# Normalised lagged-convolution mixer with residual, then top-2 expert feed-forward

A Trainium2 kernel in raw Bass, and a series of changes to it. Each change is traced through the code, then its result is given.

The kernel normalises 16 channel blocks held in `XT`, splits them into high and low halves (`xs_hi`, `xs_lo`), and runs 26 `conv` steps on the PE array against weights staged in three rotating `wc` slots. Each finished output block is added to `XT` by the Vector engine (`add_conv`), stored by the sync queue, normalised again into `xnb` and transposed, so that `logit` can score 16 token tiles against 8 experts. `BATCHES` groups those tiles for the top-2 masks, running counts and one-hot rows, from which up to 39 expert tiles are gathered and passed through a SiLU-gated feed-forward. Every SBUF buffer shown has a fixed byte address, several being laid over buffers no longer in use. The engines run separate instruction streams ordered only by counting semaphores, with `then_next` as the wait of the Vector engine or of Pool on its own last instruction.

## The inputs

The reference program's inputs, by name, type and shape:

~~~text
x: float32 [4, 512, 16, 32]
L0_conv_w3: float32 [512, 1, 3]
L0_conv_w7: float32 [512, 1, 7]
L0_conv_w15: float32 [512, 1, 15]
L0_conv_w_mix: float32 [32, 96]
L0_ffn_gate_w: float32 [8, 512]
L0_ffn_w1: float32 [8, 512, 1024]
L0_ffn_w2: float32 [8, 1024, 512]
L0_ffn_w3: float32 [8, 512, 1024]
~~~

## The kernel

This version passes the check below. Parts that the changes do not touch are left out, as marked.

~~~python
from contextlib import ExitStack
import concourse.bass as bass
from concourse import mybir
F32 = mybir.dt.float32
F32R = mybir.dt.float32r
I32 = mybir.dt.int32
ALU = mybir.AluOpType
ACT = mybir.ActivationFunctionType
AX_X = mybir.AxisListType.X
P = 128
NB = 4
L = 512
NQ = L // P
D = 32
NBLK = 16
TAPS = (3, 7, 15)
NS = len(TAPS)
LAGS = tuple(NQ * -(-(k + NQ - 1) // NQ) for k in TAPS)
TAP_AT = tuple(NBLK * sum(LAGS[n + 1:]) for n in range(NS))
PAD = max(LAGS) // NQ - 1
WB = 3
WC = 2 * LAGS[1] * D + LAGS[2] * D
XB = 4
NT = NBLK
E = 8
TILES = NT * 2 + E - 1
SLOT_TILES = 2 * -(-(TILES + 2) // 2)
UNITS = 6
TOKENS = NT * P
EPS_C = 1e-6
EPS_T = 1e-5
LONG = 5
STEPS = NS * LONG + NBLK - LONG
ORDER = (0, 1, 5, 2, 6, 3, 7, 4) + tuple(range(8, NT))
BATCHES = ((0, 8), (8, 12), (12, NT))
KB = 1024
RAW = (0, 8 * KB)
W_AT = 16 * KB
XT_AT = W_AT + 128 * KB
F_AT = XT_AT + 32 * KB
K_AT = F_AT + 16 * KB
HI_SLOT = (0, 1, 2, 3, 4, 14)
LO_SLOT = (5, 6, 7, 8, 13, 15)
RAW_SLOT = (9, 10, 11, 12)
HALO = NB * (PAD + P) * 4
def last_step(p):
    return NS * p + NS - 1 if p < LONG else p + 2 * LONG
def post_step(n):
    p = ORDER[n]
    return NS * LONG + p if p < LONG else last_step(p) + 1
def posts(t):
    return [n for n in range(NT) if post_step(n) == t]
def ended(t):
    return [p for p in range(NBLK) if last_step(p) == t]
def parts(t):
    if t < NS * LONG:
        order, head = (2 - t % NS,), NBLK - 1 - t // NS
    else:
        order, head = range(NS), NBLK - 1 - (t - 2 * LONG)
    return [(*divmod(NS * head + j, NBLK), j) for j in order]
def moment_bank(n):
    return 7 if n < BATCHES[0][1] and n % 2 else 4
def logit_bank(n):
    return 6 if BATCHES[1][0] <= n < BATCHES[1][1] else 5
def columns(t):
    return sum(LAGS[n] * D for n, _, _ in parts(t))
def metaformer(nc, xt, taps_d, mix_d, gate_d, units, out):
    with ExitStack() as ctx:
        def at(name, byte, shape, dt=F32):
            with ExitStack() as s:
                if byte:
                    s.enter_context(nc.sbuf_tensor(f"under_{name}", [P, byte // 4], F32))
                return s.enter_context(nc.sbuf_tensor(name, shape, dt))
        def sem(name):
            return ctx.enter_context(nc.semaphore(name))
        xn_dram = nc.dram_tensor("xn_rows", [TOKENS, L], F32, kind="Internal").ap()
        rows_of = [out[P * n:P * n + P, :].rearrange("(b d) (q i) -> (d q) b i", b=NB, q=NQ) for n in range(NT)]
        xn_of = [xn_dram[P * n:P * n + P, :].rearrange("(b d) (q i) -> (d q) b i", b=NB, q=NQ) for n in range(NT)]
        xs_hi = at("xs_hi", W_AT, [P, NBLK, NB, PAD + P], F32R)
# ... lines 80 to 82 left out
        mixT = at("mixT", small_at + 2560, [P, NS, D])
        xs = [at(f"xs{n}", small_at + 2944 + 2 * KB * n, [P, NB, P]) for n in range(2)]
        wc_at = W_AT + 40 * KB + NBLK * HALO
        wc = [at(f"wc{n}", wc_at + 4 * WC * n, [P, WC]) for n in range(WB)]
        wc_hi = [at(f"wc_hi{n}", wc_at + 4 * WC * (WB + n), [P, WC], F32R) for n in range(WB)]
        wc_lo = [at(f"wc_lo{n}", wc_at + 4 * WC * (2 * WB + n), [P, WC], F32R) for n in range(WB)]
        xnT = [at(f"xnT{n}", wc_at + 12 * WC * WB + 2 * KB * n, [P, NQ, P]) for n in range(2)]
        w_raw = ([at(f"w_raw{k}", RAW[k], [P, 4, 512]) for k in range(2)]
                 + [at(f"w_raw{2 + k}", W_AT + 8 * KB * s, [P, 4, 512]) for k, s in enumerate(RAW_SLOT)])
        w_hi = [at(f"w_hi{k}", W_AT + 8 * KB * s, [P, 4, 512], F32R) for k, s in enumerate(HI_SLOT)]
        w_lo = [at(f"w_lo{k}", W_AT + 8 * KB * s, [P, 4, 512], F32R) for k, s in enumerate(LO_SLOT)]
        hot_gate = at("hot_gate", RAW[0], [P, 2 * NT, 2, SLOT_TILES], F32R)
        XT = [at(f"XT{r}", XT_AT + 2 * KB * r, [P, NB, P]) for r in range(NBLK)]
        row_hot = at("row_hot", XT_AT, [P, 2 * NT, P], F32R)
        hot = at("hot", XT_AT + 16 * KB, [P, 2 * NT, SLOT_TILES])
        hot_token = at("hot_token", XT_AT + 22016, [P, 2 * NT, SLOT_TILES], F32R)
        xg = at("xg", XT_AT + 28160, [P, NQ, P])
        y = at("y", XT_AT + 30208, [P, L])
        hT_hi = at("hT_hi", F_AT, [P, 2, 4, P], F32R)
        hT_lo = at("hT_lo", F_AT + 4 * KB, [P, 2, 4, P], F32R)
        xT_hi = at("xT_hi", F_AT + 8 * KB, [P, NQ, P], F32R)
        xT_lo = at("xT_lo", F_AT + 10 * KB, [P, NQ, P], F32R)
        h = at("h", F_AT + 12 * KB, [P, 2, 512])
        xnb = [at(f"xnb{n}", F_AT + 2 * KB * n, [P, NB, P]) for n in range(XB)]
        h_at = F_AT + 12 * KB
        over = at("over", h_at, [P, E, 16])
        upto = at("upto", h_at + 512, [P, E, E])
        passed = at("passed", h_at + 768, [P, SLOT_TILES, E])
        te = at("te", h_at + 2112, [P, 3, SLOT_TILES])
        number, empty = (at(s, h_at + 2624 + 192 * n, [P, SLOT_TILES]) for n, s in enumerate(("number", "empty")))
        tile_f = at("tile_f", h_at + 3008, [P, 2 * NT])
        cursor = [K_AT]
        def keep(name, shape, dt=F32):
            size = 4
            for n in shape[1:]:
                size *= n
            t = at(name, cursor[0], shape, dt)
            cursor[0] += -(-size // 32) * 32
            return t
        ident, below, ones, iota, sumq = (keep(n, [P, P]) for n in ("ident", "below", "ones", "iota", "sumq"))
        maskq = keep("maskq", [P, NQ])
        eps = keep("eps", [P, 2])
        thresholds = keep("thresholds", [P, 16])
        rank8 = keep("rank8", [P, E])
# ... lines 127 to 149 left out
        rank = keep("rank", [P, 2 * NT])
        rank_i = keep("rank_i", [P, 3, 2 * NT], I32)
        rank_f = keep("rank_f", [P, 2, 2 * NT])
        soft = keep("soft", [P, 3, NT])
        pk, gate = (keep(n, [P, NT, 2]) for n in ("pk", "gate"))
        gate_hi = keep("gate_hi", [P, 2 * NT], F32R)
        gate_lo = keep("gate_lo", [P, 2 * NT])
        bn6 = [keep(f"bn6_{n}", [P, NB, 6]) for n in range(4)]
        spread = [keep(f"spread{n}", [P, NB, NQ, 6]) for n in range(4)]
        mv = [keep(f"mv{n}", [P, NB, 2]) for n in range(6)]
        rs = [keep(f"rs{n}", [P, NB]) for n in range(6)]
        nb = [keep(f"nb{n}", [P, NB]) for n in range(6)]
        B = [ctx.enter_context(nc.psum_tensor(f"bank{n}", [P, 512], F32)) for n in range(8)]
        x_in = [sem(f"x_in{r}") for r in range(NBLK)]
        taps_in = [sem(f"taps_in{n}") for n in range(2)]
        mix_in, gate_in = sem("mix_in"), sem("gate_in")
        consts, pool_step, dve_step, mask_made = sem("consts"), sem("pool_step"), sem("dve_step"), sem("mask_made")
        pads = sem("pads")
        x_spread, x_hop, x_var, x_sd, x_scale = (sem("x_spread"), sem("x_hop"), sem("x_var"), sem("x_sd"),
                                                 sem("x_scale"))
        x_norm, x_hi_out, x_lo_out = sem("x_norm"), sem("x_hi_out"), sem("x_lo_out")
        wc_ready, wc_hi_out, wc_lo_out = sem("wc_ready"), sem("wc_hi_out"), sem("wc_lo_out")
        step_ps, resid = sem("step_ps"), sem("resid")
        t_spread, t_hop, t_var, t_sd, t_scale = (sem("t_spread"), sem("t_hop"), sem("t_var"), sem("t_sd"),
                                                 sem("t_scale"))
        xn_ready = sem("xn_ready")
        xn_st = [sem(f"xn_st{n}") for n in range(XB)]
        acc_st = [sem(f"acc_st{n}") for n in range(4)]
        spare_st = sem("spare_st")
# ... lines 179 to 193 left out
        CONSTS = 8
        def high_half(eng, e, k):
            eng.wait_ge(raw_in[k], (e + 1) * 16)
            eng.activation(w_hi[k][:], w_raw[k][:], ACT.Copy).then_inc(hi_ready[k], 1)
        def low_half(eng, e, k):
            eng.wait_ge(hi_ready[k], e + 1)
            eng.tensor_tensor(w_lo[k][:], w_raw[k][:], w_hi[k][:], ALU.subtract).then_inc(lo_ready[k], 1)
        block = ctx.enter_context(nc.Block())
        @block.sync
        def _(sp):
            for r in range(NBLK):
                sp.dma_start(XT[r][:], xt[:, r, :, :]).then_inc(x_in[r], 16)
            def load_unit(e, k):
                sp.dma_start(w_raw[k][:], units[bass.ds(e, 1), k, :, :].rearrange("e p (c n) -> p (e c) n", c=4)
                             ).then_inc(raw_in[k], 16)
            for k in range(2):
                load_unit(0, k)
            def store_sum(p):
                sp.wait_ge(resid, p + 1)
                sp.dma_start(rows_of[ORDER.index(p)], XT[p][:]).then_inc(acc_st[p % 4], 16)
# ... lines 214 to 216 left out
            for t in range(NS * LONG, STEPS + 2):
                for p in ended(t - 1):
                    store_sum(p)
                for n in posts(t - 1):
                    sp.wait_ge(xn_ready, n + 1)
                    sp.dma_start(xn_of[n], xnb[n % XB][:]).then_inc(xn_st[n % XB], 16)
            sp.wait_ge(step_ps, STEPS)
            sp.wait_ge(wc_lo_out, STEPS)
            for k in range(2, UNITS):
                load_unit(0, k)
# ... lines 227 to 236 left out
        def _(pool):
            steps = [0]
            def then_next(ins):
                steps[0] += 1
                ins.then_inc(pool_step, 1)
                pool.wait_ge(pool_step, steps[0])
# ... lines 243 to 286 left out
            def gather(index):
                pool.indirect_dma_start(
                    out=xg[:].rearrange("p q i -> p (q i)"), out_offset=None, in_=xn_dram,
                    in_offset=bass.IndirectOffsetOnAxis(ap=index, axis=0)).then_inc(xg_in, 16)
            def pool_tile(t, t1, t2, following):
                last = pool.value_load(tile_last[0:1, bass.ds(t, 1)], min_val=0, max_val=1)
                def next_expert(k):
                    with pool.If_ne(last.val, 0):
                        low_half(pool, following, k)
# ... lines 296 to 298 left out
                pool.tensor_copy(gather_at[:], src_i[:, bass.ds(t2, 1)]).then_inc(gather_index, 1)
                pool.wait_ge(xn_st[XB - 1], 16 * NT // XB)
                pool.wait_ge(gather_index, t2)
                gather(gather_at[:, 0:1])
# ... lines 303 to 310 left out
            for n in range(XB):
                pool.wait_ge(xn_st[n], 16 * NT // XB)
            for n in range(4):
                pool.wait_ge(acc_st[n], 16 * NBLK // 4)
# ... lines 315 to 328 left out
        def _(act):
# ... lines 330 to 334 left out
            def wc_high(t):
                cols = slice(0, columns(t))
                act.wait_ge(wc_ready, t + 1)
                if t >= WB:
                    act.wait_ge(step_ps, t - WB + 1)
                act.activation(wc_hi[t % WB][:, cols], wc[t % WB][:, cols], ACT.Copy).then_inc(wc_hi_out, 1)
            def x_deviation(r):
                act.wait_ge(x_var, r + 1)
                act.wait_ge(consts, 1)
                act.activation(rs[4 + r % 2][:], mv[4 + r % 2][:, :, 1], ACT.Sqrt, bias=eps[:, 0:1], scale=1.0).then_inc(x_sd, 1)
            def x_normal(r):
                act.wait_ge(x_scale, r + 1)
                if r >= 2:
                    act.wait_ge(x_lo_out, r - 1)
                for b in range(NB):
                    ins = act.activation(xs[r % 2][:, b, :], XT[r][:, b, :], ACT.Identity,
                                         bias=nb[4 + r % 2][:, b:b + 1], scale=rs[4 + r % 2][:, b:b + 1])
                ins.then_inc(x_norm, 1)
                act.wait_ge(x_norm, r + 1)
                act.wait_ge(pads, 1)
                act.activation(xs_hi[:, r, :, PAD:], xs[r % 2][:], ACT.Copy).then_inc(x_hi_out, 1)
            def token_turned(n):
                act.wait_ge(xnT_ps, n + 1)
                if n >= 2:
                    act.wait_ge(logit_ps, n - 1)
                act.activation(xnT[n % 2][:].rearrange("p q (b d) -> p b d q", d=D),
                               B[2 + n % 2][:].rearrange("p (b d q) -> p b d q", d=D, q=NQ),
                               ACT.Copy).then_inc(xnT_out, 1)
            def deviation(n):
                act.wait_ge(t_var, n + 1)
                act.activation(rs[n % 4][:], mv[n % 4][:, :, 1], ACT.Sqrt, bias=eps[:, 1:2], scale=1.0).then_inc(t_sd, 1)
            def normal(n):
                act.wait_ge(t_scale, n + 1)
                if n >= XB:
                    act.wait_ge(xn_st[n % XB], 16 * (n // XB))
                    act.wait_ge(xnT_ps, n - XB + 1)
                for b in range(NB):
                    ins = act.activation(xnb[n % XB][:, b, :], XT[ORDER[n]][:, b, :], ACT.Identity,
                                         bias=nb[n % 4][:, b:b + 1], scale=rs[n % 4][:, b:b + 1])
                ins.then_inc(xn_ready, 1)
            wc_high(0)
            x_deviation(0)
            x_normal(0)
            wc_high(1)
            for t in range(STEPS + 3):
                if t + 1 < NBLK:
                    x_deviation(t + 1)
                    x_normal(t + 1)
                for n in posts(t - 2):
                    token_turned(n)
                for n in posts(t - 1):
                    deviation(n)
                for n in posts(t - 1):
                    normal(n)
                if t + 2 < STEPS:
                    wc_high(t + 2)
                for k, freed in ((0, 22), (1, 24)):
                    if t == freed + 1:
                        act.wait_ge(step_ps, freed)
                        high_half(act, 0, k)
            for k in range(2, UNITS):
                high_half(act, 0, k)
            act.wait_ge(ex_in, 1)
            act.activation(ex[:], ex[:], ACT.Exp).then_inc(ex_out, 1)
            act.wait_ge(xg_ps, 1)
            act.activation(xT_hi[:], B[6][:].rearrange("p (q i) -> p q i", i=P), ACT.Copy).then_inc(xT_hi_out, 1)
            def act_tile(t, following):
                last = act.value_load(tile_last[0:1, bass.ds(t, 1)], min_val=0, max_val=1)
                def next_expert(*ks):
                    with act.If_ne(last.val, 0):
                        for k in ks:
                            act.wait_ge(unit_done, t * UNITS + (k + 1))
                            high_half(act, following, k)
                def silu(j):
                    act.wait_ge(unit_done, t * UNITS + (2 * j + 1))
                    act.activation(h[:, j, :], B[2 * j][:], ACT.Silu).then_inc(silu_out, 1)
                def hi(j):
                    act.wait_ge(hT_ps, t * 2 + (j + 1))
                    act.activation(hT_hi[:, j, :, :], B[4 + j][:].rearrange("p (c n) -> p c n", n=P),
                                   ACT.Copy).then_inc(hT_hi_out, 1)
                silu(0)
                next_expert(0, 1)
# ... lines 417 to 420 left out
                act.activation(xT_hi[:], B[6][:].rearrange("p (q i) -> p q i", i=P),
                               ACT.Copy).then_inc(xT_hi_out, 1)
                hi(1)
                next_expert(3, 4)
                act.wait_ge(unit_done, t * UNITS + UNITS)
                if isinstance(t, int):
                    act.wait_ge(gate_ready, 1)
                else:
                    act.wait_ge(y_st, t * 16)
                act.activation(y[:].rearrange("p (q i) -> p q i", i=P), B[7][:].rearrange("p (i q) -> p q i", q=NQ),
                               ACT.Copy, scale=slot_gate[:, bass.ds(t, 1)]).then_inc(y_out, 1)
                next_expert(5)
            act.wait_ge(tables_ready, 1)
# ... lines 434 to 440 left out
        def _(pe):
            def x_moments(r):
                pe.wait_ge(x_spread, r + 1)
                pe.matmul(B[6 + r % 2][:, 0:NB * NQ * 6], sumq[:], spread[r % 2][:].rearrange("p b q s -> p (b q s)"),
                          start=True, stop=True).then_inc(x_hop, 1)
            def t_moments(n):
                pe.wait_ge(t_spread, n + 1)
                pe.matmul(B[moment_bank(n)][:, 0:NB * NQ * 6], sumq[:],
                          spread[2 + n % 2][:].rearrange("p b q s -> p (b q s)"),
                          start=True, stop=True).then_inc(t_hop, 1)
            def conv(t, between):
# ... lines 452 to 459 left out
                for m, (n, blk, _) in enumerate(parts(t)):
# ... lines 461 to 463 left out
                    for a in range(count):
                        cols, at_x = slice(at_col, at_col + P), slice(PAD - a, PAD - a + P)
                        first = opens and m == 0 and a == 0
                        final = closes and m == len(parts(t)) - 1 and a == count - 1
                        pe.matmul(out_bank, wc_hi[t % WB][:, cols], xs_hi[:, r, :, at_x], start=first, stop=False)
                        pe.matmul(out_bank, wc_hi[t % WB][:, cols], xs_lo[:, r, :, at_x], start=False, stop=False)
                        ins = pe.matmul(out_bank, wc_lo[t % WB][:, cols], xs_hi[:, r, :, at_x], start=False, stop=final)
                        at_col += P
                ins.then_inc(step_ps, 1)
            def turn(n):
                pe.wait_ge(xn_ready, n + 1)
                if n >= 2:
                    pe.wait_ge(xnT_out, n - 1)
                for b in range(NB):
                    ins = pe.transpose(B[2 + n % 2][:, P * b:P * b + P], xnb[n % XB][:, b, :], ident[:])
                ins.then_inc(xnT_ps, 1)
            def logit(n):
                pe.wait_ge(xnT_out, n + 1)
                for q in range(NQ):
                    ins = pe.matmul(B[logit_bank(n)][:, E * n:E * n + E], xnT[n % 2][:, q, :], gateT[:, q, :],
                                    start=(q == 0), stop=(q == NQ - 1))
                ins.then_inc(logit_ps, 1)
            def count(g):
                pe.wait_ge(mask_ready, g + 1)
                first, stop = BATCHES[g]
                for at_col, weights in ((0, below), (P, ones)):
                    for j in range(2):
                        ins = pe.matmul(B[7][:, at_col + E * first:at_col + E * stop], weights[:],
                                        masks[:, first:stop, j, :], start=(j == 0), stop=(j == 1))
                ins.then_inc(count_ps, 1)
            pe.wait_ge(consts, 3)
            x_moments(0)
            x_moments(1)
            pe.wait_ge(pads, 2)
            for t in range(STEPS + 3):
                if t == NS * LONG:
                    pe.wait_ge(consts, CONSTS)
                    pe.wait_ge(gate_in, 16)
                if t + 2 < NBLK:
                    x_moments(t + 2)
                for n in posts(t - 3):
                    logit(n)
                for n in posts(t - 1):
                    t_moments(n)
                for g, (_, stop) in enumerate(BATCHES):
                    if t == post_step(stop - 1) + 4:
                        count(g)
                def turns():
                    for n in posts(t - 2):
                        turn(n)
                if t >= STEPS or len(parts(t)) == 1:
                    turns()
                if t < STEPS:
                    conv(t, turns)
            logit(NT - 1)
            count(len(BATCHES) - 1)
            for a in range(2 * NT):
                if a % NT == 0:
# ... lines 522 to 525 left out
            def slot_weights():
                pe.wait_ge(gates_hot, 1)
                for a in range(2 * NT):
                    ins = pe.matmul(B[5][:, 0:2 * SLOT_TILES], row_hot[:, a, :],
                                    hot_gate[:, a, :, :].rearrange("p v t -> p (v t)"),
                                    start=(a == 0), stop=(a == 2 * NT - 1))
                ins.then_inc(gate_ps, 1)
            def turn_tokens(n):
                pe.wait_ge(xg_in, n * 16)
                for q in range(NQ):
                    ins = pe.transpose(B[6][:, P * q:P * q + P], xg[:, q, :], ident[:])
                ins.then_inc(xg_ps, 1)
            def product(bank, stat_hi, stat_lo, k, c, start, stop):
                hi, lo = w_hi[k][:, c, :], w_lo[k][:, c, :]
                pe.matmul(B[bank][:], stat_hi, hi, start=start, stop=False)
                pe.matmul(B[bank][:], stat_hi, lo, start=False, stop=False)
                return pe.matmul(B[bank][:], stat_lo, hi, start=False, stop=stop)
            def pe_tile(t, split):
                def up(k):
                    pe.wait_ge(lo_ready[k], split)
                    for c in range(4):
                        ins = product(k, xT_hi[:, c, :], xT_lo[:, c, :], k, c, c == 0, c == 3)
                    ins.then_inc(unit_done, 1)
                def turn_h(j):
                    pe.wait_ge(h_out, t * 2 + (j + 1))
                    for c in range(4):
                        ins = pe.transpose(B[4 + j][:, P * c:P * c + P], h[:, j, P * c:P * c + P], ident[:])
                    ins.then_inc(hT_ps, 1)
                def down(j, chunks):
                    for c in chunks:
                        ins = product(7, hT_hi[:, j, c, :], hT_lo[:, j, c, :], 4 + j, c,
                                      j == 0 and c == 0, j == 1 and c == 3)
                    return ins
# ... lines 559 to 585 left out
        def _(dve):
            steps = [0]
            def then_next(ins):
                steps[0] += 1
                ins.then_inc(dve_step, 1)
                dve.wait_ge(dve_step, steps[0])
            def spread_moments(rows, slot):
                for b in range(NB):
                    ins = dve.bn_stats(bn6[slot][:, b, :], rows[:, b, :])
                then_next(ins)
                shape = [P, NB, NQ, 6]
                return dve.tensor_tensor(spread[slot][:], bn6[slot][:].unsqueeze(2).broadcast_to(shape),
                                         maskq[:].unsqueeze(1).unsqueeze(3).broadcast_to(shape), ALU.mult)
            def join_moments(bank, out_slot):
                for b in range(NB):
                    ins = dve.bn_aggr(mv[out_slot][:, b, :], B[bank][:, NQ * 6 * b:NQ * 6 * (b + 1)])
                return ins
            def scale_of(slot):
                then_next(dve.reciprocal(rs[slot][:], rs[slot][:]))
                return dve.scalar_tensor_tensor(out=nb[slot][:], in0=mv[slot][:, :, 0], scalar=-1.0, in1=rs[slot][:],
                                                op0=ALU.mult, op1=ALU.mult)
            def x_stats(r):
                dve.wait_ge(x_in[r], 16)
                if r >= 2:
                    dve.wait_ge(x_hop, r - 1)
                spread_moments(XT[r], r % 2).then_inc(x_spread, 1)
            def x_join(r):
                dve.wait_ge(x_hop, r + 1)
                join_moments(6 + r % 2, 4 + r % 2).then_inc(x_var, 1)
            def x_scales(r):
                dve.wait_ge(x_sd, r + 1)
                scale_of(4 + r % 2).then_inc(x_scale, 1)
            def x_low(r):
                dve.wait_ge(x_hi_out, r + 1)
                dve.wait_ge(pads, 2)
                dve.tensor_tensor(xs_lo[:, r, :, PAD:], xs[r % 2][:], xs_hi[:, r, :, PAD:], ALU.subtract).then_inc(x_lo_out, 1)
            def wc_low(t):
                cols = slice(0, columns(t))
                dve.wait_ge(wc_hi_out, t + 1)
                dve.tensor_tensor(wc_lo[t % WB][:, cols], wc[t % WB][:, cols], wc_hi[t % WB][:, cols],
                                  ALU.subtract).then_inc(wc_lo_out, 1)
            def add_conv(p):
                dve.wait_ge(step_ps, last_step(p) + 1)
                ins = dve.tensor_tensor(XT[p][:], B[p % 2][:].rearrange("p (b i) -> p b i", i=P), XT[p][:], ALU.add)
                ins.then_inc(resid, 1)
            def t_stats(n):
                dve.wait_ge(resid, ORDER[n] + 1)
                if n >= 2:
                    dve.wait_ge(t_hop, n - 1)
                spread_moments(XT[ORDER[n]], 2 + n % 2).then_inc(t_spread, 1)
            def t_join(n):
                dve.wait_ge(t_hop, n + 1)
                join_moments(moment_bank(n), n % 4).then_inc(t_var, 1)
            def t_scales(n):
                dve.wait_ge(t_sd, n + 1)
                scale_of(n % 4).then_inc(t_scale, 1)
            def pick_first(values, biggest, mask):
                shape = [P, values.shape[1], E]
                chosen, number = sel[:, 0:shape[1], :], pick[:, 0:shape[1]]
                ranks = rank8[:].unsqueeze(1).broadcast_to(shape)
                then_next(dve.tensor_tensor(chosen, values, biggest.unsqueeze(2).broadcast_to(shape), ALU.is_equal))
                then_next(dve.tensor_tensor(chosen, chosen, ranks, ALU.mult))
                then_next(dve.tensor_reduce(number, chosen, AX_X, ALU.max))
                return dve.tensor_tensor(mask, ranks, number.unsqueeze(2).broadcast_to(shape), ALU.is_equal)
            def mask_batch(g):
                first, stop = BATCHES[g]
                tiles, n = slice(first, stop), stop - first
                lg, top = logits[:, tiles, :], top1[:, tiles]
                dve.wait_ge(logit_ps, stop)
                then_next(dve.tensor_copy(lg, B[logit_bank(first)][:, E * first:E * stop].rearrange("p (t e) -> p t e", e=E)))
                then_next(dve.tensor_reduce(top, lg, AX_X, ALU.max))
                then_next(pick_first(lg, top, masks[:, tiles, 0, :]))
                then_next(dve.scalar_tensor_tensor(out=rest[:, 0:n, :], in0=masks[:, tiles, 0, :], scalar=-3.0e38, in1=lg,
                                                   op0=ALU.mult, op1=ALU.add))
                then_next(dve.tensor_reduce(top2[:, 0:n], rest[:, 0:n, :], AX_X, ALU.max))
                pick_first(rest[:, 0:n, :], top2[:, 0:n], masks[:, tiles, 1, :]).then_inc(mask_ready, 1)
            def rank_batch(g):
                first, stop = BATCHES[g]
                tiles, pairs, n = slice(first, stop), slice(2 * first, 2 * stop), stop - first
                dve.wait_ge(count_ps, g + 1)
                then_next(dve.tensor_copy(counts[:, :, tiles, :], B[7][:, 0:2 * P].rearrange(
                    "p (v t e) -> p v t e", v=2, e=E)[:, :, tiles, :]))
                for m in range(first, stop):
                    then_next(dve.tensor_tensor(running[:, m + 1, :], running[:, m, :], counts[:, 1, m, :], ALU.add))
                then_next(dve.tensor_tensor(base[:, tiles, :], counts[:, 0, tiles, :], running[:, tiles, :], ALU.add))
                shape = [P, n, 2, E]
                then_next(dve.tensor_tensor(picked[:, tiles, :, :], masks[:, tiles, :, :],
                                            base[:, tiles, :].unsqueeze(2).broadcast_to(shape), ALU.mult))
                then_next(dve.tensor_reduce(rank[:, pairs], picked[:, tiles, :, :].rearrange("p t j e -> p (t j) e"),
                                            AX_X, ALU.add))
                then_next(dve.tensor_copy(rank_i[:, 2, pairs], rank[:, pairs]))
                dve.tensor_scalar(rank_i[:, 0, pairs], rank_i[:, 2, pairs], 7, None, ALU.arith_shift_right)
                then_next(dve.tensor_scalar(rank_i[:, 1, pairs], rank_i[:, 2, pairs], P - 1, None, ALU.bitwise_and))
                then_next(dve.tensor_copy(rank_f[:, :, pairs], rank_i[:, 0:2, pairs]))
            def hot_rows(g):
                first, stop = BATCHES[g]
                pairs, n = slice(2 * first, 2 * stop), 2 * (stop - first)
                for p in range(first // 2, stop // 2):
                    dve.wait_ge(acc_st[p % 4], 16 * (p // 4 + 1))
                dve.wait_ge(spare_st, 16)
                return dve.tensor_tensor(row_hot[:, pairs, :], iota[:].unsqueeze(1).broadcast_to([P, n, P]),
                                         rank_f[:, 1, pairs].unsqueeze(2).broadcast_to([P, n, P]), ALU.is_equal)
            dve.wait_ge(consts, 2)
            then_next(dve.tensor_reduce(maskq[:], ident[:].rearrange("p (d q) -> p q d", q=NQ), AX_X, ALU.add))
            dve.memset(running[:, 0, :], 0.0)
            x_stats(0)
            x_stats(1)
# ... lines 693 to 703 left out
                        add_conv(p)
            x_low(NBLK - 1)
            wc_low(NS * LONG)
            dve.wait_ge(consts, CONSTS)
            then_next(dve.tensor_tensor(earlier[:], rank8[:].unsqueeze(1).broadcast_to([P, E, E]),
                                        rank8[:].unsqueeze(2).broadcast_to([P, E, E]), ALU.is_gt))
            for t in range(NS * LONG, STEPS + 2):
                for p in ended(t - 1):
                    add_conv(p)
                for n in posts(t - 1):
                    t_join(n)
                for n in posts(t):
                    t_stats(n)
                for n in posts(t - 1):
                    t_scales(n)
                if t + 1 < STEPS:
                    wc_low(t + 1)
                for g, (_, stop) in enumerate(BATCHES[:-1]):
                    if t == post_step(stop - 1) + 3:
                        mask_batch(g)
                    if t == post_step(stop - 1) + 4:
                        rank_batch(g)
                        hot_rows(g)
                if t == 24:
                    low_half(dve, 0, 0)
            mask_batch(len(BATCHES) - 1)
            rank_batch(len(BATCHES) - 1)
            hot_rows(len(BATCHES) - 1)
            cnt = running[:, NT, :]
            then_next(dve.tensor_tensor(over[:], cnt.unsqueeze(2).broadcast_to([P, E, 16]),
                                        thresholds[:].unsqueeze(1).broadcast_to([P, E, 16]), ALU.is_gt))
            then_next(dve.tensor_reduce(ntile[:], over[:], AX_X, ALU.add))
            then_next(dve.tensor_scalar(ntile[:], ntile[:], 1.0, None, ALU.max))
            then_next(dve.tensor_tensor(upto[:], earlier[:], ntile[:].unsqueeze(1).broadcast_to([P, E, E]), ALU.mult))
            then_next(dve.tensor_reduce(start_t[:], upto[:], AX_X, ALU.add))
            then_next(dve.tensor_tensor(picked[:], masks[:], start_t[:].unsqueeze(1).unsqueeze(1)
                                        .broadcast_to([P, NT, 2, E]), ALU.mult))
            then_next(dve.tensor_reduce(tile_f[:], picked[:].rearrange("p t j e -> p (t j) e"), AX_X, ALU.add))
            then_next(dve.tensor_tensor(tile_f[:], tile_f[:], rank_f[:, 0, :], ALU.add))
            for p in range(8, NBLK):
                dve.wait_ge(acc_st[p % 4], 16 * (p // 4 + 1))
            for k in range(2):
                tiles, pairs = slice(8 * k, 8 * k + 8), slice(NT * k, NT * k + NT)
                shape = [P, NT, SLOT_TILES]
                then_next(dve.tensor_tensor(hot[:, pairs, :], iota[:, 0:SLOT_TILES].unsqueeze(1).broadcast_to(shape),
                                            tile_f[:, pairs].unsqueeze(2).broadcast_to(shape), ALU.is_equal))
                shape = [P, NT // 2, 2, SLOT_TILES]
                dve.tensor_tensor(hot_token[:, pairs, :].rearrange("p (t j) s -> p t j s", j=2),
                                  hot[:, pairs, :].rearrange("p (t j) s -> p t j s", j=2),
                                  tokid[:, tiles].unsqueeze(2).unsqueeze(3).broadcast_to(shape),
                                  ALU.mult).then_inc(slots_hot, 1)
            then_next(dve.tensor_tensor(end[:], start_t[:], ntile[:], ALU.add))
            then_next(dve.tensor_tensor(passed[0:1], iota[0:1, 0:SLOT_TILES].unsqueeze(2).broadcast_to([1, SLOT_TILES, E]),
                                        end[0:1, :].unsqueeze(1).broadcast_to([1, SLOT_TILES, E]), ALU.is_ge))
            expert, live, following = (te[0:1, k, :] for k in range(3))
            then_next(dve.tensor_reduce(expert, passed[0:1], AX_X, ALU.add))
            low_half(dve, 0, 1)
            dve.wait_ge(slot_ps, 1)
            dve.tensor_scalar(src_i[:], B[7][:, 0:SLOT_TILES], 1.0, 0.0, ALU.subtract, ALU.max).then_inc(src_ready, 1)
            dve.tensor_copy(number[:], B[7][:, 0:SLOT_TILES])
            dve.tensor_scalar(live, expert, float(E), None, ALU.is_lt)
# ... lines 765 to 773 left out
            def xT_rest(n):
                dve.wait_ge(xT_hi_out, n)
                dve.tensor_tensor(xT_lo[:], B[6][:].rearrange("p (q i) -> p q i", i=P), xT_hi[:],
                                  ALU.subtract).then_inc(xT_lo_out, 1)
# ... lines 778 to 798 left out
            def dve_tile(t, following):
                last = dve.value_load(tile_last[0:1, bass.ds(t, 1)], min_val=0, max_val=1)
                def next_expert(*ks):
                    with dve.If_ne(last.val, 0):
                        for k in ks:
                            low_half(dve, following, k)
                def gate_up(j):
                    dve.wait_ge(silu_out, t * 2 + (j + 1))
                    dve.wait_ge(unit_done, t * UNITS + (2 * j + 2))
                    dve.tensor_tensor(h[:, j, :], B[2 * j + 1][:], h[:, j, :], ALU.mult).then_inc(h_out, 1)
                def rest_of_hT(j):
                    dve.wait_ge(hT_hi_out, t * 2 + (j + 1))
                    dve.tensor_tensor(hT_lo[:, j, :, :], B[4 + j][:].rearrange("p (c n) -> p c n", n=P),
                                      hT_hi[:, j, :, :], ALU.subtract).then_inc(hT_lo_out, 1)
# ... lines 813 to 822 left out
            then_next(dve.tensor_copy(slot_gate[:], B[5][:, SLOT_TILES:2 * SLOT_TILES]))
            dve.tensor_tensor(slot_gate[:], slot_gate[:], B[5][:, 0:SLOT_TILES], ALU.add).then_inc(gate_ready, 1)
            dve_tile(0, 1)
            with dve.Fori(1, TILES) as t:
# ... lines 827 to 830 left out
def kernel(**inputs):
# ... lines 832 to 835 left out
    def unit(k):
        if k < 4:
            w = _np.asarray(inputs[("L0_ffn_w1", "L0_ffn_w3")[k % 2]])
            half = w[:, :, 512 * (k // 2):512 * (k // 2) + 512]
            return half.reshape(E, P, NQ * 512)
        half = _np.asarray(inputs["L0_ffn_w2"])[:, 512 * (k - 4):512 * (k - 4) + 512, :]
        return half.reshape(E, NQ, P, 512).transpose(0, 2, 1, 3).reshape(E, P, NQ * 512)
    def lagged(n, name):
        w, k = _np.asarray(inputs[name])[:, 0, :].reshape(NBLK, D, -1).transpose(1, 0, 2), TAPS[n]
        out = _np.zeros((D, NQ, NBLK, LAGS[n]), w.dtype)
        for p in range(NQ):
            out[:, p, :, p:p + k] = w[:, :, ::-1]
        return out.reshape(P, NBLK * LAGS[n])
# ... lines 849 to 858 left out
    for name, value in laid.items():
        a = _np.ascontiguousarray(value)
        arrays[f"in_{name}"] = a
        args.append(nc.dram_tensor(f"in_{name}", a.shape, _mybir.dt.from_np(a.dtype), kind="ExternalInput").ap())
    args.append(nc.dram_tensor("out_x", (TOKENS + P, L), F32, kind="ExternalOutput").ap())
# ... lines 864 to 871 left out
~~~

## The check

Each version is built for the chip and then run in the instruction-level simulator with its race detector on. The run must end, and the outputs must be finite and agree with the reference within bounds. A version can fail by a data race (a PSUM bank conflict among them), a semaphore race, a deadlock, NaN or inf, wrong values, a read of memory that it has not written, or a refusal by the build. The simulator fills memory that was never written with NaN and refuses most reads of bytes that still belong to an earlier tile.

## Change 1, to the kernel above

~~~diff
--- before.py
+++ after.py
@@ -32,7 +32,7 @@
 LONG = 5
 STEPS = NS * LONG + NBLK - LONG
 ORDER = (0, 1, 5, 2, 6, 3, 7, 4) + tuple(range(8, NT))
-BATCHES = ((0, 8), (8, 12), (12, NT))
+BATCHES = ((0, 8), (8, 11), (11, NT))
 KB = 1024
 RAW = (0, 8 * KB)
 W_AT = 16 * KB
@@ -357,9 +357,7 @@
                 act.wait_ge(xnT_ps, n + 1)
                 if n >= 2:
                     act.wait_ge(logit_ps, n - 1)
-                act.activation(xnT[n % 2][:].rearrange("p q (b d) -> p b d q", d=D),
-                               B[2 + n % 2][:].rearrange("p (b d q) -> p b d q", d=D, q=NQ),
-                               ACT.Copy).then_inc(xnT_out, 1)
+                act.activation(xnT[n % 2][:].rearrange("p q i -> p (q i)"), B[2 + n % 2][:], ACT.Copy).then_inc(xnT_out, 1)
             def deviation(n):
                 act.wait_ge(t_var, n + 1)
                 act.activation(rs[n % 4][:], mv[n % 4][:, :, 1], ACT.Sqrt, bias=eps[:, 1:2], scale=1.0).then_inc(t_sd, 1)
@@ -388,11 +386,10 @@
                     normal(n)
                 if t + 2 < STEPS:
                     wc_high(t + 2)
-                for k, freed in ((0, 22), (1, 24)):
-                    if t == freed + 1:
-                        act.wait_ge(step_ps, freed)
-                        high_half(act, 0, k)
-            for k in range(2, UNITS):
+                if t == 23:
+                    act.wait_ge(step_ps, 22)
+                    high_half(act, 0, 0)
+            for k in range(1, UNITS):
                 high_half(act, 0, k)
             act.wait_ge(ex_in, 1)
             act.activation(ex[:], ex[:], ACT.Exp).then_inc(ex_out, 1)
@@ -474,8 +471,9 @@
                 pe.wait_ge(xn_ready, n + 1)
                 if n >= 2:
                     pe.wait_ge(xnT_out, n - 1)
+                turned = B[2 + n % 2][:].rearrange("p (q b d) -> p b d q", q=NQ, b=NB)
                 for b in range(NB):
-                    ins = pe.transpose(B[2 + n % 2][:, P * b:P * b + P], xnb[n % XB][:, b, :], ident[:])
+                    ins = pe.transpose(turned[:, b, :, :], xnb[n % XB][:, b, :], ident[:])
                 ins.then_inc(xnT_ps, 1)
             def logit(n):
                 pe.wait_ge(xnT_out, n + 1)
@@ -501,10 +499,14 @@
                     pe.wait_ge(gate_in, 16)
                 if t + 2 < NBLK:
                     x_moments(t + 2)
+                if t >= STEPS:
+                    for n in posts(t - 1):
+                        t_moments(n)
                 for n in posts(t - 3):
                     logit(n)
-                for n in posts(t - 1):
-                    t_moments(n)
+                if t < STEPS:
+                    for n in posts(t - 1):
+                        t_moments(n)
                 for g, (_, stop) in enumerate(BATCHES):
                     if t == post_step(stop - 1) + 4:
                         count(g)
@@ -680,7 +682,7 @@
             def hot_rows(g):
                 first, stop = BATCHES[g]
                 pairs, n = slice(2 * first, 2 * stop), 2 * (stop - first)
-                for p in range(first // 2, stop // 2):
+                for p in range(first // 2, -(-stop // 2)):
                     dve.wait_ge(acc_st[p % 4], 16 * (p // 4 + 1))
                 dve.wait_ge(spare_st, 16)
                 return dve.tensor_tensor(row_hot[:, pairs, :], iota[:].unsqueeze(1).broadcast_to([P, n, P]),
@@ -724,11 +726,9 @@
                     if t == post_step(stop - 1) + 4:
                         rank_batch(g)
                         hot_rows(g)
-                if t == 24:
-                    low_half(dve, 0, 0)
+            low_half(dve, 0, 0)
             mask_batch(len(BATCHES) - 1)
             rank_batch(len(BATCHES) - 1)
-            hot_rows(len(BATCHES) - 1)
             cnt = running[:, NT, :]
             then_next(dve.tensor_tensor(over[:], cnt.unsqueeze(2).broadcast_to([P, E, 16]),
                                         thresholds[:].unsqueeze(1).broadcast_to([P, E, 16]), ALU.is_gt))
@@ -743,6 +743,8 @@
             for p in range(8, NBLK):
                 dve.wait_ge(acc_st[p % 4], 16 * (p // 4 + 1))
             for k in range(2):
+                if k == 1:
+                    hot_rows(len(BATCHES) - 1)
                 tiles, pairs = slice(8 * k, 8 * k + 8), slice(NT * k, NT * k + NT)
                 shape = [P, NT, SLOT_TILES]
                 then_next(dve.tensor_tensor(hot[:, pairs, :], iota[:, 0:SLOT_TILES].unsqueeze(1).broadcast_to(shape),
~~~

The change splits the batches at 11, makes `turn` write its banks in `xnT` order so `token_turned` copies flat, and moves `high_half` of unit 1, `low_half` of unit 0, the last `hot_rows` and the tail's `t_moments`. Two things are to be checked: whether `turned` gives each column the place `logit` reads, and whether every `conv` read of `xs_hi` under `w_hi[1]` precedes its write.

`xnb` carries (d, q) on its partitions, the order `xn_of` stores, so transposing slice `b` yields columns 4d + q. `turned` sends (b, d, q) to bank column 128q + 32b + d, and the four slices fill columns 0 to 511 once each. The flat copy keeps those positions: `xnT[n % 2][:, q, :]` holds token 32b + d of chunk q, the operand that `logit` pairs with `gateT[:, q, :]`.

`high_half(act, 0, 1)` now follows the loop in which `normal(15)` waits for `t_scale` of 16. Going back, that needs `t_sd`, `t_var`, `t_hop` and `t_spread` of 16, then `resid` of 16, which `add_conv(15)` raises after `step_ps` reaches 26. All 26 `conv` calls have read `xs_hi` by then.

`logit(11)` now writes bank 5. `mask_batch(0)` copies that bank at t = 22, and the logit's operand descends from `t_scales(11)`, issued at t = 23. `t_stats(15)` still follows `t_join(14)`, so the earlier `t_moments(15)` finds bank 4 read. `hot_rows(1)` covers pairs 16 to 21, over `XT[4]` and `XT[5]`, and waits for both. `hot_rows(2)` in trip 1 still comes ahead of the second `slots_hot` count, with a `then_next` between.

Verdict: it passes the check.

Result: the version passed the check.

## Change 2, to the kernel above

~~~diff
--- before.py
+++ after.py
@@ -341,7 +341,7 @@
             def x_deviation(r):
                 act.wait_ge(x_var, r + 1)
                 act.wait_ge(consts, 1)
-                act.activation(rs[4 + r % 2][:], mv[4 + r % 2][:, :, 1], ACT.Sqrt, bias=eps[:, 0:1], scale=1.0).then_inc(x_sd, 1)
+                act.activation(rs[2][:], mv[2][:, :, 1], ACT.Sqrt, bias=eps[:, 0:1], scale=1.0).then_inc(x_sd, 1)
             def x_normal(r):
                 act.wait_ge(x_scale, r + 1)
                 if r >= 2:
~~~

The change makes `x_deviation` read `mv[2]` and write `rs[2]`, and leaves `x_join`, `x_scales` and `x_normal` on slots `4 + r % 2`. Two things are to be checked: whether `mv[2]` holds the variance of block `r` once `x_var` reaches `r + 1`, and whether the `rs` slot that `scale_of` inverts after `x_sd` holds that block's deviation.

`x_join(r)` calls `join_moments(6 + r % 2, 4 + r % 2)`, so `x_var` of `r + 1` announces a variance in `mv[4]` or `mv[5]`. The only writer of `mv[2]` is `t_join(n)` with `n % 4` equal to 2, first `t_join(2)`. The Vector engine issues that call in its loop from `NS * LONG`. Before that loop stands `x_low(NBLK - 1)`, which waits for `x_hi_out` of 16. `x_normal(15)` raises the sixteenth count, far behind `x_deviation(0)` on the in-order activation queue.

`x_deviation(0)` comes right after `wc_high(0)`. Once `x_var` reaches 1 and `consts` is up, its `Sqrt` reads `mv[2][:, :, 1]`, which nothing has written. Its wait was satisfied by a write to `mv[4]`.

The second place fails as well. The result goes to `rs[2]`, while `scale_of(4)` takes the reciprocal of `rs[4]`, which nothing has filled by then. That read waits for `x_sd` of 1, which the faulty `Sqrt` itself raises, so the read of `mv[2]` is met first.

Verdict: it reads memory that it has not written, or goes out of bounds.

Result: the version read memory that it had not written, or went out of bounds.

~~~text
RuntimeError: Attempt to read data for sbuf tensor mv2 (id: 259) accessed memory that's uninitialized
~~~

## Change 3, to the kernel above

~~~diff
--- before.py
+++ after.py
@@ -95,9 +95,9 @@
         XT = [at(f"XT{r}", XT_AT + 2 * KB * r, [P, NB, P]) for r in range(NBLK)]
         row_hot = at("row_hot", XT_AT, [P, 2 * NT, P], F32R)
         hot = at("hot", XT_AT + 16 * KB, [P, 2 * NT, SLOT_TILES])
-        hot_token = at("hot_token", XT_AT + 22016, [P, 2 * NT, SLOT_TILES], F32R)
-        xg = at("xg", XT_AT + 28160, [P, NQ, P])
-        y = at("y", XT_AT + 30208, [P, L])
+        hot_token = at("hot_token", XT_AT + 21 * KB, [P, 2 * NT, SLOT_TILES], F32R)
+        xg = at("xg", XT_AT + 26 * KB, [P, NQ, P])
+        y = at("y", XT_AT + 28 * KB, [P, L])
         hT_hi = at("hT_hi", F_AT, [P, 2, 4, P], F32R)
         hT_lo = at("hT_lo", F_AT + 4 * KB, [P, 2, 4, P], F32R)
         xT_hi = at("xT_hi", F_AT + 8 * KB, [P, NQ, P], F32R)
~~~

The change moves `hot_token`, `xg` and `y` to lower byte offsets inside the `XT` region, leaving `row_hot` and `hot` in place. Two things are to be checked: whether `hot_token` shares no byte with `hot` while both are in use, and whether `xg` shares no byte with `hot_token` until the last read of `hot_token` is done.

`hot` has shape [P, 32, 42] in four-byte elements, 5376 bytes per partition. It starts 16384 bytes past `XT_AT` and ends at 21760. `hot_token` now starts at 21 KB, which is 21504. The last 256 bytes of `hot`, part of pair 30 and all of pair 31, are therefore the first 256 of `hot_token`, pair 0 and part of pair 1.

In the `for k in range(2)` loop, trip 0 writes `hot` pairs 0 to 15 under `then_next`, then `hot_token` pairs 0 to 15, which only raises `slots_hot`. Trip 1 opens by writing `hot` pairs 16 to 31, with no wait on that last instruction. Both instructions write the shared 256 bytes, and no semaphore orders the two. Even in issue order, `hot` comparison results would replace the products just put in `hot_token`.

`hot_token` ends at 26880 while `xg` starts at 26 KB, 26624, so another 256 bytes are shared. The gather index comes from `src_i`, which the Vector engine writes after waiting for `slot_ps`, behind both trips. The clash over `hot` is met first.

Verdict: it fails with a data race.

Result: the version failed with a data race.

~~~text
RaceCondition: Single-core race (core 0)
WRITE(hot) without proper synchronization with prior op WRITE(hot_token) which is DVE instruction #503, but this WRITE is only synchronized with DVE instructions through #502.
Prior Instruction I-3050 : DVE TensorTensor wait:S[dve_step]>=145 out=[dt.float32r@hot_token_set:[[1344, 128], [1, 672]]] in=[dt.float32@hot_set:[[1344, 128], [1, 672]], dt.float32@tokid_set:[[16, 128], [1, 8], [0, 2], [0, 42]]] op=AluOpType.mult  update:S[slots_hot]++1
Current Instruction I-3051 : DVE TensorTensor out=[dt.float32@hot_set+672:[[1344, 128], [1, 672]]] in=[dt.float32@iota_set:[[128, 128], [0, 16], [1, 42]], dt.float32@tile_f_set+16:[[32, 128], [1, 16], [0, 42]]] op=AluOpType.is_equal  update:S[dve_step]++1
~~~

## Change 4, on top of change 1

~~~diff
--- before.py
+++ after.py
@@ -712,10 +712,14 @@
             for t in range(NS * LONG, STEPS + 2):
                 for p in ended(t - 1):
                     add_conv(p)
+                if t >= STEPS:
+                    for n in posts(t):
+                        t_stats(n)
                 for n in posts(t - 1):
                     t_join(n)
-                for n in posts(t):
-                    t_stats(n)
+                if t < STEPS:
+                    for n in posts(t):
+                        t_stats(n)
                 for n in posts(t - 1):
                     t_scales(n)
                 if t + 1 < STEPS:
~~~

The change issues `t_stats` ahead of `t_join` on the Vector engine in the iterations from `STEPS` on. Two things are to be checked: whether `t_moments(NT - 1)` cannot write its bank before `t_join(NT - 2)` has read the moments there, and whether the `t_hop` count that `t_stats(NT - 1)` awaits, which also frees its `spread` slot, is reached without that `t_join`.

`posts(25)` is [14], `posts(26)` is [15] and `STEPS` is 26. `moment_bank` gives bank 4 for both tiles. At t = 26 the Vector engine now issues `add_conv(15)`, `t_stats(15)`, then `t_join(14)`. The PE array issues `t_moments(14)` in its iteration 26 and `t_moments(15)` first in iteration 27. The latter waits only for `t_spread` of 16, raised by the last instruction of `t_stats(15)`. In between stand `logit(12)` and `turn(13)`; the wait of `turn(13)` for `xn_ready` of 14 goes back to `t_scales(13)`, in Vector iteration 25. None of these waits covers `t_join(14)`.

`t_stats(15)` waits for `t_hop` of 14. `t_moments(13)`, the earlier reader of `spread[3]`, raises that in PE iteration 25, so the slot is free and no `t_join(14)` is needed. Its other wait, for `resid` of 16, is met by `add_conv(15)`.

So `t_spread` reaches 16 while the four `bn_aggr` reads of `t_join(14)` are still queued, and the matmul for tile 15 writes bank 4 against them. The Trainium skill, in "PSUM — Partial Sum Buffer", states that hardware does not arbitrate such a pair: it raises an error and reads can be corrupted.

Verdict: it fails with a data race.

Result: the version failed with a data race.

~~~text
PsumBankConflict: PSUM bank conflict (core 0): PE WRITE(bank4) and the earlier DVE READ(bank4) both use PSUM bank 4, partitions 0-31, and nothing orders them: the earlier instruction is DVE instruction #458 and engine PE is only synchronized with DVE instructions through #454. Two engines may not access one 2048-byte PSUM bank within the same 32-partition quadrant at the same time, reads included and whether or not their bytes overlap (here partitions 0-127 on DVE and 0-127 on PE): the bank is one single-ported RAM per partition and the hardware does not arbitrate. On trn2 the NEFF runs to completion and NRT reports TRAINIUM_NC_ERROR_TYPE_PSUM_COLLISION (NRT_EXEC_COMPLETED_WITH_ERR, code 1004), a colliding read can return corrupted data and a colliding Activation or DVE write is mostly dropped; measured for every pairing of a PE write, an Activation read or write and a DVE read or write in one block, clean across quadrants and across banks. Order the two with a semaphore wait, or put them on different banks. (neuron-cc's scheduler fences such pairs, in a pass concourse does not run; Tile serializes the accesses to each PSUM bank.)
[cut]
~~~

## Change 5, to the kernel above

~~~diff
--- before.py
+++ after.py
@@ -357,9 +357,7 @@
                 act.wait_ge(xnT_ps, n + 1)
                 if n >= 2:
                     act.wait_ge(logit_ps, n - 1)
-                act.activation(xnT[n % 2][:].rearrange("p q (b d) -> p b d q", d=D),
-                               B[2 + n % 2][:].rearrange("p (b d q) -> p b d q", d=D, q=NQ),
-                               ACT.Copy).then_inc(xnT_out, 1)
+                act.activation(xnT[n % 2][:].rearrange("p q i -> p (q i)"), B[2 + n % 2][:], ACT.Copy).then_inc(xnT_out, 1)
             def deviation(n):
                 act.wait_ge(t_var, n + 1)
                 act.activation(rs[n % 4][:], mv[n % 4][:, :, 1], ACT.Sqrt, bias=eps[:, 1:2], scale=1.0).then_inc(t_sd, 1)
~~~

The change replaces the permuting copy in `token_turned` with a flat copy of `B[2 + n % 2]` into `xnT[n % 2]`. Two things are to be checked: whether the columns `turn` writes in the bank already stand in the order in which `logit` reads `xnT` against `gateT`, and whether `xnT_ps` and `logit_ps` still order the copy against `turn` and earlier `logit` reads.

`xnb` has (d, q) on its partitions, as `xn_of` shows with "(b d) (q i) -> (d q) b i". `turn` still writes slice `b` to bank columns `P * b:P * b + P`, so the element for (b, d, q) stands in column 128b + 4d + q. `xnT` is [P, NQ, P], and a flat copy puts column 128b + 4d + q at `xnT[:, b, 4d + q]`. `logit` reads `xnT[:, q, :]` as chunk q of every token, with column 32b + d meaning token 32b + d, and sums the four chunks. Now the first index is a group `b`, and the column mixes d with q. Chunk 1 of token 0, for instance, should be (b, d, q) = (0, 0, 1), but that read finds (1, 0, 0). Each logit sums products of unrelated row pieces with `gateT`.

`token_turned` still waits for `xnT_ps` of `n + 1` and, from n = 2, for `logit_ps` of `n - 1`. `turn` waits for `xnT_out` of `n - 1`. The order of copies holds and every element is written.

The masks, gates and expert assignments built from these logits are wrong, so finite but wrong feed-forward terms reach the output.

Verdict: it gives wrong values.

Result: the version gave wrong values.

~~~text
output 0 (4, 512, 16, 32): relative error 6.164e-02 (under 2e-2 is asked for); farthest at (3, 174, 2, 6): 1.4308335781097412 for 1.0941035747528076
~~~

## Change 6, to the kernel above

~~~diff
--- before.py
+++ after.py
@@ -95,9 +95,9 @@
         XT = [at(f"XT{r}", XT_AT + 2 * KB * r, [P, NB, P]) for r in range(NBLK)]
         row_hot = at("row_hot", XT_AT, [P, 2 * NT, P], F32R)
         hot = at("hot", XT_AT + 16 * KB, [P, 2 * NT, SLOT_TILES])
-        hot_token = at("hot_token", XT_AT + 22016, [P, 2 * NT, SLOT_TILES], F32R)
-        xg = at("xg", XT_AT + 28160, [P, NQ, P])
-        y = at("y", XT_AT + 30208, [P, L])
+        hot_token = at("hot_token", XT_AT + 21 * KB, [P, 2 * NT, SLOT_TILES], F32R)
+        xg = at("xg", XT_AT + 26 * KB, [P, NQ, P])
+        y = at("y", XT_AT + 28 * KB, [P, L])
         hT_hi = at("hT_hi", F_AT, [P, 2, 4, P], F32R)
         hT_lo = at("hT_lo", F_AT + 4 * KB, [P, 2, 4, P], F32R)
         xT_hi = at("xT_hi", F_AT + 8 * KB, [P, NQ, P], F32R)
@@ -108,9 +108,9 @@
         over = at("over", h_at, [P, E, 16])
         upto = at("upto", h_at + 512, [P, E, E])
         passed = at("passed", h_at + 768, [P, SLOT_TILES, E])
-        te = at("te", h_at + 2112, [P, 3, SLOT_TILES])
-        number, empty = (at(s, h_at + 2624 + 192 * n, [P, SLOT_TILES]) for n, s in enumerate(("number", "empty")))
-        tile_f = at("tile_f", h_at + 3008, [P, 2 * NT])
+        te = at("te", h_at + 2048, [P, 3, SLOT_TILES])
+        number, empty = (at(s, h_at + 2560 + 160 * n, [P, SLOT_TILES]) for n, s in enumerate(("number", "empty")))
+        tile_f = at("tile_f", h_at + 2880, [P, 2 * NT])
         cursor = [K_AT]
         def keep(name, shape, dt=F32):
             size = 4
@@ -156,9 +156,9 @@
         gate_lo = keep("gate_lo", [P, 2 * NT])
         bn6 = [keep(f"bn6_{n}", [P, NB, 6]) for n in range(4)]
         spread = [keep(f"spread{n}", [P, NB, NQ, 6]) for n in range(4)]
-        mv = [keep(f"mv{n}", [P, NB, 2]) for n in range(6)]
-        rs = [keep(f"rs{n}", [P, NB]) for n in range(6)]
-        nb = [keep(f"nb{n}", [P, NB]) for n in range(6)]
+        mv = [keep(f"mv{n}", [P, NB, 2]) for n in range(3)]
+        rs = [keep(f"rs{n}", [P, NB]) for n in range(3)]
+        nb = [keep(f"nb{n}", [P, NB]) for n in range(3)]
         B = [ctx.enter_context(nc.psum_tensor(f"bank{n}", [P, 512], F32)) for n in range(8)]
         x_in = [sem(f"x_in{r}") for r in range(NBLK)]
         taps_in = [sem(f"taps_in{n}") for n in range(2)]
@@ -341,14 +341,14 @@
             def x_deviation(r):
                 act.wait_ge(x_var, r + 1)
                 act.wait_ge(consts, 1)
-                act.activation(rs[4 + r % 2][:], mv[4 + r % 2][:, :, 1], ACT.Sqrt, bias=eps[:, 0:1], scale=1.0).then_inc(x_sd, 1)
+                act.activation(rs[2][:], mv[2][:, :, 1], ACT.Sqrt, bias=eps[:, 0:1], scale=1.0).then_inc(x_sd, 1)
             def x_normal(r):
                 act.wait_ge(x_scale, r + 1)
                 if r >= 2:
                     act.wait_ge(x_lo_out, r - 1)
                 for b in range(NB):
                     ins = act.activation(xs[r % 2][:, b, :], XT[r][:, b, :], ACT.Identity,
-                                         bias=nb[4 + r % 2][:, b:b + 1], scale=rs[4 + r % 2][:, b:b + 1])
+                                         bias=nb[2][:, b:b + 1], scale=rs[2][:, b:b + 1])
                 ins.then_inc(x_norm, 1)
                 act.wait_ge(x_norm, r + 1)
                 act.wait_ge(pads, 1)
@@ -362,7 +362,7 @@
                                ACT.Copy).then_inc(xnT_out, 1)
             def deviation(n):
                 act.wait_ge(t_var, n + 1)
-                act.activation(rs[n % 4][:], mv[n % 4][:, :, 1], ACT.Sqrt, bias=eps[:, 1:2], scale=1.0).then_inc(t_sd, 1)
+                act.activation(rs[n % 2][:], mv[n % 2][:, :, 1], ACT.Sqrt, bias=eps[:, 1:2], scale=1.0).then_inc(t_sd, 1)
             def normal(n):
                 act.wait_ge(t_scale, n + 1)
                 if n >= XB:
@@ -370,7 +370,7 @@
                     act.wait_ge(xnT_ps, n - XB + 1)
                 for b in range(NB):
                     ins = act.activation(xnb[n % XB][:, b, :], XT[ORDER[n]][:, b, :], ACT.Identity,
-                                         bias=nb[n % 4][:, b:b + 1], scale=rs[n % 4][:, b:b + 1])
+                                         bias=nb[n % 2][:, b:b + 1], scale=rs[n % 2][:, b:b + 1])
                 ins.then_inc(xn_ready, 1)
             wc_high(0)
             x_deviation(0)
@@ -611,10 +611,10 @@
                 spread_moments(XT[r], r % 2).then_inc(x_spread, 1)
             def x_join(r):
                 dve.wait_ge(x_hop, r + 1)
-                join_moments(6 + r % 2, 4 + r % 2).then_inc(x_var, 1)
+                join_moments(6 + r % 2, 2).then_inc(x_var, 1)
             def x_scales(r):
                 dve.wait_ge(x_sd, r + 1)
-                scale_of(4 + r % 2).then_inc(x_scale, 1)
+                scale_of(2).then_inc(x_scale, 1)
             def x_low(r):
                 dve.wait_ge(x_hi_out, r + 1)
                 dve.wait_ge(pads, 2)
@@ -635,10 +635,10 @@
                 spread_moments(XT[ORDER[n]], 2 + n % 2).then_inc(t_spread, 1)
             def t_join(n):
                 dve.wait_ge(t_hop, n + 1)
-                join_moments(moment_bank(n), n % 4).then_inc(t_var, 1)
+                join_moments(moment_bank(n), n % 2).then_inc(t_var, 1)
             def t_scales(n):
                 dve.wait_ge(t_sd, n + 1)
-                scale_of(n % 4).then_inc(t_scale, 1)
+                scale_of(n % 2).then_inc(t_scale, 1)
             def pick_first(values, biggest, mask):
                 shape = [P, values.shape[1], E]
                 chosen, number = sel[:, 0:shape[1], :], pick[:, 0:shape[1]]
~~~

The change packs `hot_token`, `xg`, `y` and the scratch from `te` to `tile_f` at lower offsets, and cuts `mv`, `rs` and `nb` to three slots each. Two things are to be checked: whether neighbours such as `hot` and `hot_token`, or `passed` and `te`, share no live bytes, and whether no slot is rewritten before `x_normal` or `normal` has finished reading it.

`hot` ends 21760 bytes past `XT_AT` and `hot_token` starts at 21504. `passed` ends at `h_at + 2112` and `te` starts at `h_at + 2048`. These neighbours share live bytes, and `hot` against `hot_token` is a fault of its own. All are written behind the Vector engine's step loops.

For the x slots, `x_normal(0)` reads `nb[2]` and `rs[2]` and then waits on `x_norm`. `x_deviation(1)` follows it on the same queue, and `x_scales(1)` waits for `x_sd` of 2, so those reads are finished before either slot changes.

`mv[2]` is the slot that breaks. `x_scales(0)` ends in a `scalar_tensor_tensor` that reads `mv[2]` and raises only `x_scale`; the `then_next` ahead of it covers just the reciprocal. `x_join(1)` now writes `mv[2]` too and waits only for `x_hop` of 2. `x_moments(1)` raises that after `x_stats(1)`, issued before any scale exists, so the count says nothing about `x_scales(0)`. Issued behind that read, the `bn_aggr` write is unordered against it; issued ahead, it would destroy block 0's moments. This happens at the second block, long before the packed scratch is touched.

Verdict: it fails with a data race.

Result: the version failed with a data race.

~~~text
RaceCondition: Single-core race (core 0)
WRITE(mv2) without proper synchronization with prior op READ(mv2) which is DVE instruction #18, but this WRITE is only synchronized with DVE instructions through #17.
Prior Instruction I-2203 : DVE TensorScalarPtr wait:S[dve_step]>=4 out=[dt.float32@nb2_set:[[4, 128], [1, 4]]] in=[dt.float32@mv2_set:[[8, 128], [2, 4]], -1, dt.float32@rs2_set:[[4, 128], [1, 4]]] op0=AluOpType.mult reverse0=False op1=AluOpType.mult reverse1=False apply_transpose=False is_tensor_scalar_addr=False is_scalar_tensor_tensor=True is_tensor_tensor_scan=False negate_second_output=False  update:S[x_scale]++1
Current Instruction I-2205 : DVE BNStatsAggregate wait:S[x_hop]>=2 out=[dt.float32@mv2_set:[[8, 128], [1, 2]]] in=[dt.float32@bank7_set:[[512, 128], [1, 24]]] 
~~~

## Change 7, on top of change 1

~~~diff
--- before.py
+++ after.py
@@ -59,6 +59,8 @@
         order, head = range(NS), NBLK - 1 - (t - 2 * LONG)
     return [(*divmod(NS * head + j, NBLK), j) for j in order]
 def moment_bank(n):
+    if n == NT - 1:
+        return 6
     return 7 if n < BATCHES[0][1] and n % 2 else 4
 def logit_bank(n):
     return 6 if BATCHES[1][0] <= n < BATCHES[1][1] else 5
@@ -386,10 +388,11 @@
                     normal(n)
                 if t + 2 < STEPS:
                     wc_high(t + 2)
-                if t == 23:
-                    act.wait_ge(step_ps, 22)
-                    high_half(act, 0, 0)
-            for k in range(1, UNITS):
+                for k, freed in ((0, 22), (1, 24)):
+                    if t == freed + 1:
+                        act.wait_ge(step_ps, freed)
+                        high_half(act, 0, k)
+            for k in range(2, UNITS):
                 high_half(act, 0, k)
             act.wait_ge(ex_in, 1)
             act.activation(ex[:], ex[:], ACT.Exp).then_inc(ex_out, 1)
@@ -712,10 +715,14 @@
             for t in range(NS * LONG, STEPS + 2):
                 for p in ended(t - 1):
                     add_conv(p)
+                if t >= STEPS:
+                    for n in posts(t):
+                        t_stats(n)
                 for n in posts(t - 1):
                     t_join(n)
-                for n in posts(t):
-                    t_stats(n)
+                if t < STEPS:
+                    for n in posts(t):
+                        t_stats(n)
                 for n in posts(t - 1):
                     t_scales(n)
                 if t + 1 < STEPS:
~~~

The change gives the last token tile's moments bank 6, issues `t_stats` before `t_join` from `STEPS` on, and returns unit 1's `high_half` to the step loop. Two things are to be checked: whether `t_moments(NT - 1)` writes no bank that `t_join(NT - 2)` has still to read, and whether `B[6]` holds no logits still awaiting `mask_batch` at that write.

At t = 26 the Vector engine issues `t_stats(15)` before `t_join(14)`. `t_stats(15)` needs `resid` of 16 and `t_hop` of 14, and the latter comes from `t_moments(13)` in PE iteration 25, so it does not depend on `t_join(14)`. `t_moments(15)` can start once `t_spread` is 16, with `t_join(14)` still queued. `t_join(14)` reads bank 4, while `moment_bank(15)` is now 6, so the two meet in no bank. `t_join(15)` takes its bank from the same function.

The moments fill columns 0 to 95 of `B[6]`. Its logits are those of tiles 8 to 10, columns 64 to 87, since the second batch is (8, 11). `mask_batch(1)` runs at t = `post_step(10) + 3` = 24, after `logit_ps` of 11, and copies them out under `then_next`. `t_stats(15)` comes two iterations later, so `t_spread` of 16 implies the copy is finished.

No later logit uses bank 6. `turn_tokens` does, after a gather from `xn_dram`; Pool waits for 64 on every `xn_st`, which includes the store for n = 15, made after `t_scales(15)`. Unit 1's `high_half` regains the place and the wait for `step_ps` of 24 that it has in the passing kernel above.

Verdict: it passes the check.

Result: the version passed the check.

## Change 8, to the kernel above

~~~diff
--- before.py
+++ after.py
@@ -388,11 +388,10 @@
                     normal(n)
                 if t + 2 < STEPS:
                     wc_high(t + 2)
-                for k, freed in ((0, 22), (1, 24)):
-                    if t == freed + 1:
-                        act.wait_ge(step_ps, freed)
-                        high_half(act, 0, k)
-            for k in range(2, UNITS):
+                if t == 23:
+                    act.wait_ge(step_ps, 22)
+                    high_half(act, 0, 0)
+            for k in range(1, UNITS):
                 high_half(act, 0, k)
             act.wait_ge(ex_in, 1)
             act.activation(ex[:], ex[:], ACT.Exp).then_inc(ex_out, 1)
~~~

The change moves `high_half(act, 0, 1)` from iteration 25 to after the step loop and drops its explicit wait on `step_ps`. Two things are to be checked: whether every `conv` read of the `xs_hi` bytes under `w_hi[1]` is ordered before that write by the waits that remain, and whether `hi_ready[1]` is raised without needing work that follows `low_half(dve, 0, 1)`.

After the loop, the activation engine has passed `normal(15)` in iteration 27, which waits for `t_scale` of 16. `t_scales(15)` needs `t_sd` of 16 from `deviation(15)`, which needs `t_var` from `t_join(15)`, which needs `t_hop` from `t_moments(15)`. That needs `t_spread` from `t_stats(15)`, which waits for `resid` of 16. `add_conv(15)` raises it after `step_ps` of 26. Each `conv` raises `step_ps` on its last matmul, and the Trainium skill, in "TensorE: Matmul & The Clock Gate", states that matmuls complete in program order. All 26 steps have read `xs_hi` before `w_hi[1]` is written, whichever blocks lie under it.

`high_half(act, 0, 1)` itself needs only `raw_in[1]` of 16, from a load queued at the start. Ahead of it stands `token_turned(15)`, which needs `turn(15)`, and so `xn_ready` of 16. The PE array's `count(1)` before it needs `mask_batch(1)` at t = 25, inside the Vector loop. Everything required of the Vector engine thus precedes `low_half(dve, 0, 1)`, so `hi_ready[1]` rises and no circle forms.

Verdict: it passes the check.

Result: the version passed the check.
